# A change to a kernel

A Trainium2 kernel in raw Bass. Each change is traced through the code before it is run; then its result is given, and at the end why.

## The inputs

From the reference program:

~~~python
kernel_name = 'mk_prb_d1_jaxref_r8_77c25b'
~~~

The reference program's inputs, by name, type and shape:

~~~text
L0_attn_source: float32 [32, 256, 128]
L0_attn_Wq: float32 [16, 128, 64]
L0_attn_bq: float32 [16, 64]
L0_attn_Wk: float32 [16, 128, 64]
L0_attn_bk: float32 [16, 64]
L0_attn_Wv: float32 [16, 128, 64]
L0_attn_bv: float32 [16, 64]
L0_attn_Wc: float32 [1024, 128]
L0_attn_bc: float32 [128]
L0_ffn_gate_w: float32 [8, 128]
L0_ffn_gate_b: float32 [8]
L0_ffn_w1: float32 [8, 256, 128]
L0_ffn_b1: float32 [8, 256]
L0_ffn_w3: float32 [8, 256, 128]
L0_ffn_b3: float32 [8, 256]
L0_ffn_w2: float32 [8, 128, 128]
L0_ffn_b2: float32 [8, 128]
L0_ffn_sw1: float32 [256, 128]
L0_ffn_sb1: float32 [256]
L0_ffn_sw3: float32 [256, 128]
L0_ffn_sb3: float32 [256]
L0_ffn_sw2: float32 [128, 128]
L0_ffn_sb2: float32 [128]
~~~

## The kernel

This version passes the check below. Parts that the changes do not touch are left out, as marked.

~~~python
from contextlib import ExitStack
import numpy as np
import concourse.bass as bass
from concourse import mybir
ALU = mybir.AluOpType
ACT = mybir.ActivationFunctionType
AX = mybir.AxisListType
F32 = mybir.dt.float32
F32R = mybir.dt.float32r
I32 = mybir.dt.int32
U32 = mybir.dt.uint32
P = 128
H, DK = 16, 64
PAIRS = H // 2
STEPS = PAIRS
E = 8
NE = E + 1
LIMIT = 7.0
ALPHA = 1.702
EPS = 1e-5
MASKED = -1e30
GROUP = 4
XS = 3
HALVES = 2
FIRST_R, END_R = 6, 30
R_PER_SEQ = STEPS - 2
def is_int(v):
    return isinstance(v, int)
def units_before(b):
    if is_int(b) and b <= FIRST_R:
        return 2 * b
    if is_int(b) and b > END_R:
        return 2 * FIRST_R + STEPS * (END_R - FIRST_R) + 2 * (b - END_R)
    return STEPS * b - (STEPS - 2) * FIRST_R
def adds_before(b):
    if is_int(b):
        if b <= FIRST_R:
            return max(b - 1, 0)
        n = FIRST_R - 1 + 1 + 3
        if b <= END_R:
            return n + 7 * (b - FIRST_R - 1)
        n += 7 * (END_R - FIRST_R - 1) + 4
        return n + (b - END_R - 1)
    return 7 * b + (FIRST_R + 3 - 7 * (FIRST_R + 1))
def add_index_of_seq(b):
    late = 3 if not is_int(b) or FIRST_R <= b < END_R else 0
    return adds_before(b + 1) + late
def add_index_of_tile(b, j):
    if j >= 3:
        return adds_before(b + 1) + j - 3
    late = 0 if is_int(b) and b == FIRST_R else 3
    return adds_before(b) + late + 1 + j
# ... lines 53 to 57 left out
        there = not is_int(b) or 0 <= b < end
        self.shared = there and s < 2
        self.routed = there and s >= 2 and routing
        self.there = self.shared or self.routed
# ... lines 62 to 67 left out
def build(nc, source, Wq, bq, Wk, bk, Wv, bv, Wc, bc, gate_w, gate_b, w1, b1, w3, b3, w2, b2,
          sw1, sb1, sw3, sb3, sw2, sb2, out):
    B, L, D = source.shape
    assert D == P and L == 2 * P
    KT = L // P
    TILES = B * KT
    TOKENS = TILES * P
    GROUPS = TILES // GROUP
    HT = TILES // HALVES
    RT = 2 * HT + E
    assert RT * HALVES == R_PER_SEQ * (END_R - FIRST_R)
    SCALE = float(DK) ** -0.5
    QCOLS = [L - P * kt for kt in range(KT)]
    QOFF = [sum(QCOLS[:kt]) for kt in range(KT)]
    SW = sum(QCOLS)
    HALF_SEQS = B // HALVES
    SCATTERS = 4
    SCATTERS_LATE = 9
    SCATTER_STEPS = -(-2 * HT // SCATTERS)
    STATS_FIRST = 3
    STATS_PARTS = [slice(0, 2 * GROUP * STATS_FIRST), slice(2 * GROUP * STATS_FIRST, TILES)]
    SMALL, CONSTS = 7, 7
    RT_CHOSEN, RT_COUNTED, RT_STEPS = 25, 37, 52
    x_rows = source.rearrange("b l d -> (b l) d")
    out_rows = out.rearrange("b l d -> (b l) d")
    xnT_dram = nc.dram_tensor("xnT_dram", (B, P, 2 * L), F32).ap()
    xn_dram = nc.dram_tensor("xn_dram", (TOKENS + P, P), F32).ap()
    sum_dram = nc.dram_tensor("sum_dram", (TOKENS + P, P), F32).ap()
    bias_dram = nc.dram_tensor("bias_dram", (NE, 2, 2 * P), F32).ap()
    slots_dram = [nc.dram_tensor(f"slots_dram{h}", (P * RT, 2), I32).ap() for h in range(HALVES)]
    ctx = ExitStack()
    with ctx:
        def sb(name, shape, dt=F32):
            return ctx.enter_context(nc.sbuf_tensor(name, shape, dt))
        def ps(name):
            return ctx.enter_context(nc.psum_tensor(name, [P, 512], F32))
        def sem(name):
            return ctx.enter_context(nc.semaphore(name))
        ident = sb("ident", [P, P])
# ... lines 107 to 109 left out
        before = sb("before", [P, P], F32R)
# ... lines 111 to 170 left out
        xu = sb("xu", [P, 2, P])
        xuT = [sb(f"xuT{part}", [P, 2, P], F32R) for part in range(2)]
# ... lines 173 to 181 left out
        p_qk, p_v, p_s0, p_s1, p_o, p_acc, p_h, p_t = [ps(n) for n in
            ("p_qk", "p_v", "p_s0", "p_s1", "p_o", "p_acc", "p_h", "p_t")]
# ... lines 184 to 241 left out
        heads_ready = sem("heads_ready")
# ... lines 243 to 247 left out
        xuT_done = sem("xuT_done")
        xuT_hi = sem("xuT_hi")
        xuT_lo = sem("xuT_lo")
# ... lines 251 to 258 left out
        aT_done = sem("aT_done")
        aT_ready = sem("aT_ready")
# ... lines 261 to 264 left out
        def apart(eng):
            eng.sem_inc(waits_apart, 1)
        def unit(b, s):
            return Unit(b, s, B)
        def group_at(b, s, late):
            if not is_int(b):
                return None
            k = STEPS * b + s - late
            g = k // 2 + 1
            return g if k >= 0 and k % 2 == 0 and g < GROUPS else None
        def half_at(b, s, late):
            if not is_int(b):
                return None
            for h in range(HALVES):
                if STEPS * b + s == 2 * (GROUPS // HALVES * (h + 1) - 2) + 3 + late:
                    return h
            return None
        def w13_raw(e):
            return raw[:, 3 if e == E else 2 + e % 2, 0:4 * P].rearrange("p (w u d) -> p w u d", w=2, u=2)
        w2_raw = raw[:, 0, :].rearrange("p (e f) -> p e f", e=E)
        sw2_raw, gate_raw = raw_first[:, 0, :], raw_first[0:E, 1, :]
        def stats_at(b, s):
            k = STEPS * b + s if is_int(b) else 0
            return STATS_FIRST + k // 2 if k % 2 and k // 2 < GROUPS // 2 - STATS_FIRST else None
        w13_steps = (3, 4, 6, 11, 12, 14, 19, 20)
        def w13_at(b, s):
            return w13_steps.index(STEPS * b + s) if is_int(b) and STEPS * b + s in w13_steps else None
        def w2_at(b, s):
            return b if is_int(b) and b < E // 4 and s == 2 else None
        weight_of_slot = slot[:, :, 1:2].bitcast(F32)
        def normalise(eng, g):
            eng.wait_ge(rstd_done, 2 if g < 2 * STATS_FIRST else 4)
            eng.wait_ge(xg_in[g % 2], 16 * (g // 2 + 1))
            for t in range(GROUP):
                n = g * GROUP + t
                ins = eng.tensor_scalar(xg[:, g % 2, t, :], xg[:, g % 2, t, :], moments[:, n, 0:1], rstd[:, n:n + 1],
                                        ALU.subtract, ALU.mult)
            ins.then_inc(xn_done[g > 0], 1)
        block = ctx.enter_context(nc.Block())
        def main_loop(eng, sequence):
            for i in range(FIRST_R // 2 + 1):
                for par in range(2):
                    sequence(i, par)
            with eng.Fori(FIRST_R // 2 + 1, END_R // 2) as i:
                for par in range(2):
                    sequence(i, par)
            for i in range(END_R // 2, B // 2):
                for par in range(2):
                    sequence(i, par)
        @block.sync
        def _(sp):
            def load_x(g):
                sp.dma_start(xg[:, g % 2], x_rows[g * GROUP * P:(g + 1) * GROUP * P].rearrange("(t p) d -> p t d", p=P)).then_inc(xg_in[g % 2], 16)
            load_x(0)
            raw13, raw2 = bias13_raw, bias2[0]
            for w, (routed, shared) in enumerate(((b1, sb1), (b3, sb3))):
                sp.dma_start(raw13[w * NE:w * NE + E, :], routed).then_inc(bias_raw_in, 16)
                sp.dma_start(raw13[w * NE + E:w * NE + NE, :], shared.rearrange("(a f) -> a f", a=1)).then_inc(bias_raw_in, 16)
            sp.dma_start(raw2[0:E, :], b2).then_inc(bias_raw_in, 16)
# ... lines 324 to 326 left out
            def load_w13(e):
                for w, (routed, shared) in enumerate(((w1, sw1), (w3, sw3))):
                    src = routed[e] if e < E else shared
                    sp.dma_start(w13_raw(e)[:, w], src.rearrange("(u p) d -> p u d", p=P)).then_inc(raw_13_in[1 if e == E else e % 2], 16)
            load_w13(E)
            sp.dma_start(sw2_raw, sw2).then_inc(first_raw_in, 16)
# ... lines 333 to 344 left out
            def spread_bias(e0, e1):
                src = bias_dram[e0:e1].rearrange("e w f -> (e w f)").rearrange("(a n) -> a n", a=1)
                sp.dma_start(b13[:, e0 * 4 * P:e1 * 4 * P], src.to_broadcast([P, (e1 - e0) * 4 * P])).then_inc(b13_in[e0 == 0], 16)
# ... lines 348 to 357 left out
            def store_xn(g):
                sp.wait_ge(xn_done[g > 0], max(g, 1))
                sp.dma_start(xn_dram[g * GROUP * P:(g + 1) * GROUP * P].rearrange("(t p) d -> p t d", p=P), xg[:, g % 2]).then_inc(xn_stored[g % 2], 16)
            def store_xnT(g):
                sp.wait_ge(xnT_lo, g + 1)
                for part in range(2):
                    n = GROUP // KT
                    dst = xnT_dram[g * n:(g + 1) * n].rearrange("s p (a l) -> p s a l", a=2)[:, :, part]
                    sp.dma_start(dst, xnT[part][:, g % 2].bitcast(F32).rearrange("p (s l) -> p s l", l=L)).then_inc(xnT_stored[g % 2], 16)
            def load_seq(b, par):
                sp.dma_start(xT[par][:, :, :].bitcast(F32).rearrange("p a l -> p (a l)"),
                             xnT_dram[bass.ds(b, 1)].rearrange("s p n -> (s p) n")).then_inc(xT_in[par], 16)
            def copy_out(lo, hi):
                def rows(t):
                    return t[lo:hi].rearrange("(a r) d -> a (r d)", a=P)
                sp.dma_start(rows(out_rows), rows(sum_dram)).then_inc(out_stored, 16)
            def load_slots(h):
                sp.wait_ge(scattered[h], 16 * 2 * HT)
                sp.dma_start(slots[:, h * RT:(h + 1) * RT, :].rearrange("p j c -> p (j c)"),
                             slots_dram[h].rearrange("(p j) c -> p (j c)", p=P)).then_inc(slots_in[h], 16)
# ... lines 378 to 384 left out
            def init_sum(k):
                lo, hi = k * TOKENS // 4, (k + 1) * TOKENS // 4
                sp.dma_start(sum_dram[lo:hi].rearrange("(a r) d -> a (r d)", a=P), x_rows[lo:hi].rearrange("(a r) d -> a (r d)", a=P)).then_inc(sum_init, 16)
# ... lines 388 to 414 left out
            def reload(i0, i1):
                with sp.Fori(i0, i1) as i:
                    for par in range(2):
                        sp.wait_ge(v_proj, PAIRS // 2 * (2 * i + par + 1))
                        apart(sp)
                        load_seq(2 * i + par + 2, par)
# ... lines 421 to 435 left out
        def _(pool):
            pool.memset(b2r[:, :].bitcast(F32), 0.0).then_inc(zeroed, 1)
            pool.memset(ident[:, :], 0.0).then_inc(zeroed, 1)
            pool.memset(mask[:, :], 0.0).then_inc(zeroed, 1)
            pool.memset(before_f[:, :], 1.0).then_inc(zeroed, 1)
# ... lines 441 to 456 left out
            def scatter_slots(h, part, first):
                if part == 0:
                    pool.wait_ge(slots_init, 16 * HALVES)
                    pool.wait_ge(rt, RT_STEPS * (h + 1))
                late = max(part - first, 0)
                n0 = (part - late) * SCATTERS + late * SCATTERS // 2
                n1 = n0 + (SCATTERS // 2 if part >= first else SCATTERS)
                for n in range(n0, min(n1, 2 * HT)):
                    c, t = divmod(n, HT)
                    pool.indirect_dma_start(
                        out=slots_dram[h][:, :], out_offset=bass.IndirectOffsetOnAxis(ap=slot_row[:, h, c, t:t + 1], axis=0),
                        in_=pairs[:, h, c, t, :], in_offset=None).then_inc(scattered[h], 16)
            def gather(u):
# ... lines 470 to 476 left out
                if not is_int(u.r) or u.r >= 2:
                    pool.wait_ge(xuT_done, u.r - 1)
                    apart(pool)
                pool.wait_ge(slot_ready, u.r + 1)
# ... lines 481 to 483 left out
            def before_add(n):
                if is_int(n) and n == 0:
                    pool.wait_ge(sum_init, 16 * 6)
                else:
                    pool.wait_ge(added, 16 * n)
                    apart(pool)
            def add_tile(u):
                pool.wait_ge(yu_ready, u.r + 1)
                apart(pool)
                before_add(add_index_of_tile(u.b, u.j))
                pool.indirect_dma_start(out=sum_dram[:, :], out_offset=bass.IndirectOffsetOnAxis(ap=slot[:, u.j, 0:1].bitcast(U32), axis=0),
                                        in_=yu[:, u.q, :], in_offset=None, compute_op=ALU.add).then_inc(added, 16)
            def add_seq(b, par):
                pool.wait_ge(y_ready, b + 1)
                apart(pool)
                before_add(add_index_of_seq(b))
                pool.dma_start(sum_dram[bass.ds(b * L, L)].rearrange("(t p) d -> p t d", p=P), yout[par][:, :, :],
                               accum_op=ALU.add).then_inc(added, 16)
            def sequence(i, par):
                b = 2 * i + par
                for s in range(STEPS):
                    g = group_at(b, s, 0)
                    if g is not None:
                        normalise(pool, g)
                    nxt = unit(b, s + 2)
                    if s + 2 < STEPS and nxt.routed:
                        gather(nxt)
                    u = unit(b, s - 3)
                    if u.routed:
                        add_tile(u)
                    if s == 3 and not (is_int(b) and b == 0):
                        add_seq(b - 1, 1 - par)
                    for part in range(2 * SCATTER_STEPS):
                        h = half_at(b, s, SCATTERS_LATE + part)
                        if h is not None:
                            scatter_slots(h, part, STEPS * (FIRST_R - b) - s + part)
            main_loop(pool, sequence)
            add_seq(B - 1, 1)
        @block.scalar
        def _(act):
            def load_stats(g):
                if g >= XS:
                    act.wait_ge(stats_done, g - XS + 1)
                act.dma_start(xs[:, g % XS], x_rows[g * 2 * GROUP * P:(g + 1) * 2 * GROUP * P].rearrange("(t p) d -> p t d", p=P)).then_inc(xs_in[g % XS], 16)
            def split_w13(e, bank):
                act.wait_ge(wT_done, 1 if e == E else e + 2)
                for w in range(2):
                    ins = act.activation(w13[0][:, (4 * e + 2 * w) * P:(4 * e + 2 * w + 2) * P].rearrange("p (two j) -> p two j", two=2),
                                         bank[:, 2 * P * w:2 * P * (w + 1)].rearrange("p (j two) -> p two j", two=2), ACT.Copy)
                ins.then_inc(wT_hi, 1)
            def halve_w2(e, n, bank, k):
                act.wait_ge(w2T_done, k)
                act.activation(w2T[:, e * P:(e + n) * P], bank[:, 0:n * P], ACT.Copy, scale=0.5).then_inc(w2T_ready, 1)
            def take_root(part):
                act.wait_ge(moments_done, part + 1)
                cols = STATS_PARTS[part]
                act.activation(rstd[:, cols], rstd[:, cols], ACT.Sqrt).then_inc(std_done, 1)
# ... lines 541 to 544 left out
            for i in range(3):
                act.activation(wqkv[0][:, i, :], raw[:, i, :], ACT.Copy).then_inc(qkv_hi, 1)
            split_w13(E, p_s[0])
            halve_w2(E, 1, p_h, 1)
            act.activation(gateT[0][:, :], p_h[:, P:P + E], ACT.Copy).then_inc(gate_hi, 1)
            def split_xnT(g):
                act.wait_ge(xnT_done, g + 1)
                if g >= 2:
                    act.wait_ge(xnT_stored[g % 2], 32 * (g // 2))
                act.activation(xnT[0][:, g % 2, :], p_t[:, :], ACT.Copy).then_inc(xnT_hi, 1)
            def copy_logits(g):
                act.wait_ge(gate_done, g + 1)
                act.activation(logits[:, g * GROUP:(g + 1) * GROUP, :].rearrange("p t e -> p (t e)"), p_t[:, 0:GROUP * E],
                               ACT.Copy).then_inc(logits_ready, 1)
            def qk_evac(b, p):
                act.wait_ge(qk_proj, PAIRS * b + p + 1)
                for j in range(2):
                    ins = act.activation(qk[:, p % 2, j, :], p_qk[:, j * L:(j + 1) * L], ACT.Identity, bias=bqk[:, j, p:p + 1])
                ins.then_inc(qk_ready, 1)
            def exps(b, p, hh):
                if hh == 0 and not (is_int(b) and b == 0 and p < 2):
                    act.wait_ge(av_done, PAIRS * b + p - 1)
                act.wait_ge(masked, 2 * (PAIRS * b + p) + hh + 1)
                for kt in range(KT):
                    cols = slice(QOFF[kt], QOFF[kt] + QCOLS[kt])
                    ins = act.activation(probs[:, p % 2, hh, cols], masked_s[:, p % 2, hh, cols], ACT.Exp,
                                         bias=neg_max[:, p % 2, hh, kt:kt + 1], scale=-1.0,
                                         accum_out=denom[:, p % 2, kt, hh:hh + 1])
                ins.then_inc(probs_ready, 1)
            def heads_evac(b, p):
                act.wait_ge(av_done, PAIRS * b + p + 1)
                if not (is_int(b) and b == 0 and p < 2):
                    act.wait_ge(wc_done, PAIRS * b + p - 1)
                act.activation(headsT[:, p % 2, :], p_o[:, 0:L], ACT.Copy).then_inc(heads_ready, 1)
            def split_xu(u):
                act.wait_ge(xuT_done, u.r + 1)
                act.activation(xuT[0][:, u.q, :], p_o[:, L:L + P], ACT.Copy).then_inc(xuT_hi, 1)
            def tanh(u):
                act.wait_ge(g_ready, u.n + 1)
                act.activation(th[:, u.q, :], gmin[:, u.q, :], ACT.Tanh, scale=ALPHA / 2).then_inc(tanh_done, 1)
            def evac_aT(u):
                act.wait_ge(aT_done, u.n + 1)
                act.activation(aT[:, u.q, :], p_t[:, P:2 * P], ACT.Copy).then_inc(aT_ready, 1)
            def weigh(u):
                act.wait_ge(yu_done, u.r + 1)
                if not is_int(u.r) or u.r >= 2:
                    b, j = (u.b, u.j - 2) if u.j >= 2 else (u.b - 1, u.j + R_PER_SEQ - 2)
                    act.wait_ge(added, 16 * (add_index_of_tile(b, j) + 1))
                act.activation(yu[:, u.q, :], p_t[:, 2 * P:3 * P], ACT.Copy, scale=weight_of_slot[:, u.j, :]).then_inc(yu_ready, 1)
            def sequence(i, par):
                b = 2 * i + par
                for s in range(STEPS):
                    if s + 1 < PAIRS:
                        qk_evac(b, s + 1)
                    elif not (is_int(b) and b == B - 1):
                        qk_evac(b + 1, 0)
                    exps(b, s, 0)
                    if unit(b, s - 1).there:
                        evac_aT(unit(b, s - 1))
                    if not (is_int(b) and b == 0 and s == 0):
                        heads_evac(*((b, s - 1) if s else (b - 1, PAIRS - 1)))
                    if w13_at(b, s) is not None:
                        split_w13(w13_at(b, s), p_h)
                    if w2_at(b, s) is not None:
                        halve_w2(4 * w2_at(b, s), 4, p_h, w2_at(b, s) + 2)
                    exps(b, s, 1)
                    if unit(b, s).there:
                        tanh(unit(b, s))
                    u = unit(b, s + 1)
                    if s + 1 < STEPS and u.routed:
                        split_xu(u)
                    if unit(b, s - 2).routed:
                        weigh(unit(b, s - 2))
                    g = group_at(b, s, 1)
                    if g is not None:
                        split_xnT(g)
                    g = group_at(b, s, 2)
                    if g is not None:
                        copy_logits(g)
                    g = stats_at(b, s)
# ... lines 625 to 631 left out
                        act.activation(score[:, :, :], score[:, :, :], ACT.Exp).then_inc(gate_exp, 1)
            split_xnT(0)
            act.wait_ge(xnT_hi, 1)
            for par in range(2):
                act.activation(xT[par][:, 0, :], xnT[0][:, 0, par * L:(par + 1) * L].bitcast(F32), ACT.Copy).then_inc(first_xT, 1)
            act.wait_ge(small_in, 16 * SMALL)
            qk_evac(0, 0)
            copy_logits(0)
            main_loop(act, sequence)
            heads_evac(B - 1, PAIRS - 1)
        @block.tensor
        def _(pe):
            def three(dst, stat, mov, start, stop, **kw):
                pe.matmul(dst, stat[0], mov[0], start=start, stop=False, **kw)
                pe.matmul(dst, stat[1], mov[0], start=False, stop=False, **kw)
                return pe.matmul(dst, stat[0], mov[1], start=False, stop=stop, **kw)
            def turn_w13(e, bank):
                if e < E:
                    pe.wait_ge(wT_lo, e + 1)
                pe.wait_ge(raw_13_in[1 if e == E else e % 2], 32 if e == E else 32 * (e // 2 + 1 + e % 2))
                for w in range(2):
                    for u in range(2):
                        ins = pe.transpose(bank[:, (2 * w + u) * P:(2 * w + u + 1) * P], w13_raw(e)[:, w, u, :], ident[:, :])
                ins.then_inc(wT_done, 1)
            def turn_w2(k):
                pe.wait_ge(raw_w2_in, 16)
                for e in range(4):
                    ins = pe.transpose(p_h[:, e * P:(e + 1) * P], w2_raw[:, 4 * k + e, :], ident[:, :])
                ins.then_inc(w2T_done, 1)
            pe.wait_ge(consts, 3)
            turn_w13(E, p_s[0])
            pe.wait_ge(first_raw_in, 32)
            pe.transpose(p_h[:, 0:P], sw2_raw, ident[:, :])
            pe.transpose(p_h[:, P:P + E], gate_raw, ident[0:E, 0:E]).then_inc(w2T_done, 1)
            def wait_turned(b, s):
                if STEPS * b + s >= 1:
                    pe.wait_ge(aT_ready, units_before(b) + min(s, 2))
            def turn_xn(g, b, s):
                pe.wait_ge(xn_done[g > 0], max(g, 1))
                if g >= 1:
                    pe.wait_ge(logits_ready, g)
                wait_turned(b, s)
                for t in range(GROUP):
                    ins = pe.transpose(p_t[:, t * P:(t + 1) * P], xg[:, g % 2, t, :], ident[:, :])
                ins.then_inc(xnT_done, 1)
            def gate(g, b, s):
                pe.wait_ge(xnT_lo, g + 1)
                wait_turned(b, s)
                for t in range(GROUP):
                    cols = slice(t * P, (t + 1) * P)
                    ins = three(p_t[:, t * E:(t + 1) * E], [xnT[k][:, g % 2, cols] for k in range(2)],
                                [gateT[k][:, :] for k in range(2)], start=True, stop=True, skip_group_check=True)
                ins.then_inc(gate_done, 1)
            def count_tokens(h, b):
                pe.wait_ge(h_biased, units_before(b + 1))
                pe.wait_ge(wT_lo, NE)
                pe.wait_ge(rt, RT_STEPS * h + RT_CHOSEN)
                m = chosen[:, :, :].rearrange("p t e -> p (t e)")
                pe.matmul(p_h[:, 0:HT * E], before[:, :], m, start=True, stop=True, skip_group_check=True)
                pe.matmul(p_h[:, HT * E:2 * HT * E], ones[:, :], m, start=True, stop=True, skip_group_check=True).then_inc(counted, 1)
            def turn_xu(u, b, s):
                pe.wait_ge(xu_in[u.j % 2], 16 * ((u.r - u.j % 2) // 2 + 1) if is_int(u.r) else 8 * (u.r - u.j % 2) + 16)
                pe.wait_ge(heads_ready, PAIRS * b + s)
                pe.transpose(p_o[:, L:L + P], xu[:, u.j % 2, :], ident[:, :]).then_inc(xuT_done, 1)
            def unit_in(u, par):
                if not (is_int(u.n) and u.n == 0):
                    pe.wait_ge(h_biased, u.n)
                if u.tt == 0 and is_int(u.b) and 0 < u.b <= 3:
                    pe.wait_ge(wT_lo, sum(k < STEPS * u.b for k in w13_steps) + 1)
                for h in range(HALVES):
                    if u.tt == 0 and is_int(u.b) and h in [half_at(u.b - 1, s, 6) for s in range(2, STEPS)]:
                        pe.wait_ge(rt, RT_STEPS * h + RT_COUNTED)
                if u.shared:
                    stat = [xT[par][:, k, u.tt * P:(u.tt + 1) * P] for k in range(2)]
                    w = [w[:, E * 4 * P:] for w in w13]
                else:
                    pe.wait_ge(xuT_lo, u.r + 1)
                    stat = [xuT[k][:, u.q, :] for k in range(2)]
                    at = bass.ds(expert[u.j] * (4 * P), 4 * P)
                    w = [w[:, at] for w in w13]
                three(p_h[:, :], stat, w, start=True, stop=True).then_inc(h_done, 1)
            def unit_turn(u, b, s):
                pe.wait_ge(a_ready, u.n + 1)
                g = group_at(b, s, 2)
                if g is not None:
                    pe.wait_ge(xnT_lo, g + 1)
                g = group_at(b, s, 3)
                if g is not None:
                    pe.wait_ge(logits_ready, g + 1)
                if unit(b, s - 3).routed:
                    pe.wait_ge(yu_ready, unit(b, s - 3).r + 1)
                pe.transpose(p_t[:, P:2 * P], act_a[:, u.q, :], ident[:, :]).then_inc(aT_done, 1)
            def unit_out(u, b, s):
                pe.wait_ge(aT_ready, u.n + 1)
                nxt = unit(b, s - 1)
                if nxt.there:
                    pe.wait_ge(aT_ready, nxt.n + 1)
                if u.shared:
                    pe.matmul(p_acc[:, u.tt * P:(u.tt + 1) * P], aT[:, u.q, :], w2T[:, E * P:], start=False, stop=False,
                              skip_group_check=True)
                else:
                    at = bass.ds(expert[u.j] * P, P)
                    dst = p_t[:, 2 * P:3 * P]
                    pe.matmul(dst, aT[:, u.q, :], w2T[:, at], start=True, stop=False, skip_group_check=True)
                    pe.matmul(dst, ones2[:, :], b2r[:, at], start=False, stop=True, skip_group_check=True).then_inc(yu_done, 1)
            def project_qk(b, p, par):
                if p == 0:
                    if is_int(b) and b < 2:
                        pe.wait_ge(first_xT, 4)
                    else:
                        pe.wait_ge(xT_in[par], 16 * ((b - par) // 2) if is_int(b) else 8 * (b - par))
                if not (is_int(b) and b == 0 and p == 0):
                    pe.wait_ge(qk_ready, PAIRS * b + p)
                for j in range(2):
                    ins = three(p_qk[:, j * L:(j + 1) * L], [w[:, j, p * P:(p + 1) * P] for w in wqkv],
                                [xT[par][:, k, :] for k in range(2)], start=True, stop=True)
                ins.then_inc(qk_proj, 1)
            def scores(b, p):
                pe.wait_ge(qk_ready, PAIRS * b + p + 1)
                if not (is_int(b) and b == 0 and p == 0):
                    pe.wait_ge(masked, 2 * (PAIRS * b + p))
                for kt in range(KT):
                    for hh in range(2):
                        rows = slice(DK * hh, DK * (hh + 1))
                        ins = pe.matmul(p_s[hh][:, QOFF[kt]:QOFF[kt] + QCOLS[kt]],
                                        qk[rows, p % 2, 1, kt * P:(kt + 1) * P], qk[rows, p % 2, 0, kt * P:L],
                                        start=True, stop=True, skip_group_check=True)
                        if kt == KT - 1:
                            ins.then_inc(scores_done, 1)
            def project_v(b, g, par):
                if not (is_int(b) and b == 0 and g == 0):
                    pe.wait_ge(v_biased, PAIRS // 2 * b + g)
                cols = slice(g * 2 * P, (g + 1) * 2 * P)
                for kt in range(KT):
                    dst = p_v[:, kt * 2 * P:(kt + 1) * 2 * P]
                    ins = three(dst, [xT[par][:, k, kt * P:(kt + 1) * P] for k in range(2)],
                                [w[:, 2, cols] for w in wqkv], start=True, stop=True)
                ins.then_inc(v_proj, 1)
            def values(b, p, turned):
                pe.wait_ge(v_scaled, PAIRS * b + p + 1)
                if turned and turned.routed:
                    pe.wait_ge(xuT_lo, turned.r + 1)
                if not (is_int(b) and b == 0 and p == 0):
                    pe.wait_ge(heads_ready, PAIRS * b + p)
                for kt in range(KT):
                    for hh in range(2):
                        rows = slice(DK * hh, DK * (hh + 1))
                        ins = pe.matmul(p_o[rows, kt * P:L], vs[:, p % 2, kt, rows],
                                        probs[:, p % 2, hh, QOFF[kt]:QOFF[kt] + QCOLS[kt]],
                                        start=(kt == 0), stop=(kt == KT - 1), skip_group_check=True)
                ins.then_inc(av_done, 1)
            def out_projection(b, p):
                pe.wait_ge(heads_ready, PAIRS * b + p + 1)
                if p == 0 and not (is_int(b) and b == 0):
                    pe.wait_ge(y_ready, b)
                for tt in range(KT):
                    ins = pe.matmul(p_acc[:, tt * P:(tt + 1) * P], headsT[:, p % 2, tt * P:(tt + 1) * P], wc[:, p, :],
                                    start=(p == 0 and tt == 0), stop=False, skip_group_check=True)
                ins.then_inc(wc_done, 1)
            def pair_before(b, s, late):
                if s >= late:
                    return b, s - late
                return None if is_int(b) and b == 0 else (b - 1, s - late + PAIRS)
            expert = [None] * R_PER_SEQ
            def load_expert(r, j):
                expert[j] = pe.value_load(tile_expert[0:1, bass.ds(r, 1)], min_val=0, max_val=E - 1)
            def sequence(i, par):
                b = 2 * i + par
                r0 = R_PER_SEQ * (b - FIRST_R)
                for s in range(STEPS):
                    scores(b, s)
                    h = half_at(b, s, 6)
                    if h is not None:
                        count_tokens(h, b)
                    u, out_u, nxt = unit(b, s), unit(b, s - 2), unit(b, s + 1)
                    if s + 1 == STEPS or not nxt.routed:
                        nxt = None
                    if u.routed:
                        if is_int(u.r) and u.r % RT == 0:
                            pe.wait_ge(rt, RT_STEPS * (u.r // RT + 1))
                        load_expert(u.r, u.j)
                    if out_u.routed and s < 2:
                        load_expert(out_u.r, out_u.j)
                    if pair_before(b, s, 1):
                        values(*pair_before(b, s, 1), u)
                    if unit(b, s - 1).there:
                        unit_turn(unit(b, s - 1), b, s)
                    if u.there:
                        unit_in(u, par)
                    if w2_at(b, s) is not None:
                        pe.wait_ge(h_biased, units_before(b + 1))
                        turn_w2(w2_at(b, s))
                    if w13_at(b, s) is not None:
                        pe.wait_ge(w2T_ready, min(b, 1) + 2)
                        turn_w13(w13_at(b, s), p_h)
                    if s + 2 < PAIRS:
                        project_qk(b, s + 2, par)
                    elif not (is_int(b) and b == B - 1):
                        project_qk(b + 1, s + 2 - PAIRS, 1 - par)
                    if s % 2 and s + 1 < STEPS:
                        project_v(b, (s + 1) // 2, par)
                    elif s % 2 and not (is_int(b) and b == B - 1):
                        project_v(b + 1, 0, 1 - par)
                    if pair_before(b, s, 2):
                        out_projection(*pair_before(b, s, 2))
                    if nxt:
                        turn_xu(nxt, b, s)
                    if out_u.there:
                        unit_out(out_u, b, s)
                    g = group_at(b, s, 1)
                    if g is not None:
                        turn_xn(g, b, s)
                    g = group_at(b, s, 2)
                    if g is not None:
                        gate(g, b, s)
            turn_xn(0, 0, 0)
            pe.wait_ge(weights_ready, 2)
            project_qk(0, 0, 0)
            project_v(0, 0, 0)
            project_qk(0, 1, 0)
            pe.wait_ge(weights_ready, 3)
            gate(0, 0, 0)
            pe.wait_ge(bias_in, 16 * 2)
            pe.wait_ge(small_in, 16 * SMALL)
            main_loop(pe, sequence)
            out_projection(B - 1, PAIRS - 2)
            values(B - 1, PAIRS - 1, None)
            out_projection(B - 1, PAIRS - 1)
        @block.vector
        def _(dve):
            dve.memset(zeros[:, :], 0.0).then_inc(zeroed_dve, 1)
            dve.memset(ones2[:, :].bitcast(F32), 0.0).then_inc(zeroed_dve, 1)
            dve.wait_ge(zeroed_dve, 2)
            for row in (0, 32):
                dve.memset(ones2[row:row + 1, :].bitcast(F32), 1.0)
            dve.memset(ones[:, :].bitcast(F32), 1.0)
# ... lines 868 to 875 left out
            dve.wait_ge(bias_hi, 1)
            dve.tensor_tensor(bias2[2][:, :], bias2[0][:, :], bias2[1][:, :].bitcast(F32), ALU.subtract).then_inc(bias_lo, 1)
            dve.wait_ge(consts, 3)
            dve.tensor_copy(before[:, :], before_f[:, :])
            def statistics(g):
                dve.wait_ge(xs_in[g % XS], 16 * (g // XS + 1))
                for t in range(2 * GROUP):
                    ins = dve.bn_stats(stats[:, g % XS, t, :], xs[:, g % XS, t, :])
                ins.then_inc(stats_done, 1)
                dve.wait_ge(stats_done, g + 1)
                for t in range(2 * GROUP):
                    ins = dve.bn_aggr(moments[:, 2 * GROUP * g + t, :], stats[:, g % XS, t, :])
                return ins
            def add_eps(part):
                dve.wait_ge(rstd_done, 2 * part + 1)
                cols = STATS_PARTS[part]
                dve.tensor_scalar(rstd[:, cols], moments[:, cols, 1], EPS, None, ALU.add).then_inc(moments_done, 1)
            def invert_std(part):
                dve.wait_ge(std_done, part + 1)
                cols = STATS_PARTS[part]
                dve.reciprocal(rstd[:, cols], rstd[:, cols]).then_inc(rstd_done, 1)
                dve.wait_ge(rstd_done, 2 * part + 2)
            def split_w13(e, bank):
                dve.wait_ge(wT_hi, 1 if e == E else e + 2)
                for w in range(2):
                    def halves(t):
                        return t[:, (4 * e + 2 * w) * P:(4 * e + 2 * w + 2) * P].rearrange("p (two j) -> p two j", two=2)
                    ins = dve.tensor_tensor(halves(w13[1]), bank[:, 2 * P * w:2 * P * (w + 1)].rearrange("p (j two) -> p two j", two=2),
                                            halves(w13[0]).bitcast(F32), ALU.subtract)
                ins.then_inc(wT_lo, 1)
            for g in range(STATS_FIRST):
# ... lines 907 to 911 left out
            for i in range(3):
                dve.wait_ge(qkv_hi, i + 1)
                ins = dve.tensor_tensor(wqkv[1][:, i, :], raw[:, i, :], wqkv[0][:, i, :].bitcast(F32), ALU.subtract)
            ins.then_inc(weights_ready, 1)
            def split_xnT(g):
                dve.wait_ge(xnT_hi, g + 1)
                if g >= 2:
                    dve.wait_ge(xnT_stored[g % 2], 32 * (g // 2))
                dve.tensor_tensor(xnT[1][:, g % 2, :], p_t[:, :], xnT[0][:, g % 2, :].bitcast(F32), ALU.subtract).then_inc(xnT_lo, 1)
            k = [0]
            def then(ins):
                k[0] += 1
                ins.then_inc(rt, 1)
                dve.wait_ge(rt, k[0])
            def over_experts(t):
                return t[:, :].unsqueeze(2).to_broadcast([P, HT, E])
            def subtract_max(h):
                lg = logits[:, h * HT:(h + 1) * HT, :]
                dve.wait_ge(logits_ready, GROUPS // HALVES * (h + 1))
                then(dve.tensor_reduce(red[0][:, :], lg, AX.X, ALU.max))
                dve.tensor_tensor(score[:, :, :], lg, over_experts(red[0]), ALU.subtract).then_inc(gate_sub, 1)
            def gate_softmax(h):
                dve.wait_ge(consts, CONSTS)
                dve.wait_ge(gate_exp, h + 1)
                then(dve.tensor_reduce(red[0][:, :], score[:, :, :], AX.X, ALU.add))
                then(dve.reciprocal(red[1][:, :], red[0][:, :]))
                then(dve.tensor_tensor(score[:, :, :], score[:, :, :], over_experts(red[1]), ALU.mult))
                then(dve.tensor_tensor(ranked[:, :, :], score[:, :, :], gate_bb[:, :].unsqueeze(1).to_broadcast([P, HT, E]), ALU.add))
# ... lines 940 to 953 left out
            def choose_first(h):
                choose(h, 0)
            def choose_second(h):
                choose(h, 1)
                then(dve.tensor_tensor(chosen[:, :, :], hit[0][:, :, :], hit[1][:, :, :], ALU.add))
                assert k[0] == RT_STEPS * h + RT_CHOSEN, k[0]
            def place(h):
# ... lines 961 to 968 left out
                then(dve.tensor_tensor_scan(per_e[2][:, :], per_e[1][:, :], per_e[0][:, :], 0.0, ALU.mult, ALU.add))
                then(dve.tensor_tensor(per_e[3][:, :], per_e[2][:, :], per_e[0][:, :], ALU.subtract))
                then(dve.tensor_scalar(per_e[3][:, :], per_e[3][:, :], float(P), None, ALU.mult))
                then(dve.tensor_tensor(upto[:, :, :], upto[:, :, :], count[:, :, :], ALU.subtract))
                then(dve.tensor_tensor(upto[:, :, :], upto[:, :, :], per_e[3][:, :].unsqueeze(2).to_broadcast([P, E, HT]), ALU.add))
                then(dve.tensor_tensor(ranked[:, :, :], p_h[:, 0:HT * E].rearrange("p (t e) -> p t e", e=E),
                                       upto[:, :, :].rearrange("p e t -> p t e"), ALU.add))
                assert k[0] == RT_STEPS * h + RT_COUNTED, k[0]
            def place_choice(h, c):
                then(dve.tensor_tensor(scratch[:, :, :], hit[c][:, :, :], ranked[:, :, :], ALU.mult))
                then(dve.tensor_reduce(slot_f[0][:, :], scratch[:, :, :], AX.X, ALU.add))
                then(dve.tensor_copy(slot_i[0][:, :], slot_f[0][:, :]))
                then(dve.tensor_single_scalar(slot_i[1][:, :], slot_i[0][:, :], P - 1, ALU.bitwise_and))
                then(dve.tensor_single_scalar(slot_i[2][:, :], slot_i[0][:, :], 7, ALU.arith_shift_right))
                then(dve.scalar_tensor_tensor(out=slot_row[:, h, c, :], in0=slot_i[1][:, :], scalar=float(RT), in1=slot_i[2][:, :],
                                              op0=ALU.mult, op1=ALU.add))
            def place_first(h):
                place_choice(h, 0)
            def place_second(h):
                place_choice(h, 1)
                then(dve.tensor_tensor(end_cmp[:, :, :], tile_no[:, :].unsqueeze(2).to_broadcast([P, RT, E]),
                                       per_e[2][:, :].unsqueeze(1).to_broadcast([P, RT, E]), ALU.is_ge))
                then(dve.tensor_reduce(tile_e[:, :], end_cmp[:, :, :], AX.X, ALU.add))
                then(dve.tensor_scalar(tile_expert[:, h * RT:(h + 1) * RT], tile_e[:, :], float(E - 1), None, ALU.min))
                assert k[0] == RT_STEPS * (h + 1), k[0]
# ... lines 994 to 1007 left out
            def bias_values(b, g):
                if not (is_int(b) and b == 0 and g == 0):
                    dve.wait_ge(v_scaled, PAIRS * b + 2 * g)
                dve.wait_ge(v_proj, PAIRS // 2 * b + g + 1)
                dve.tensor_tensor(vb[:, :, :], p_v[:, :].rearrange("p (t n) -> p t n", t=KT),
                                  bv_bb[:, g * 2 * P:(g + 1) * 2 * P].unsqueeze(1).to_broadcast([P, KT, 2 * P]), ALU.add).then_inc(v_biased, 1)
            def invert_denom(b, p):
                dve.wait_ge(probs_ready, 2 * (PAIRS * b + p) + 2)
                dve.reciprocal(rdenom[:, p % 2], denom[:, p % 2]).then_inc(rdenom_done, 1)
            def scale_values(b, p):
                dve.wait_ge(rdenom_done, PAIRS * b + p + 1)
                dve.wait_ge(v_biased, PAIRS // 2 * b + p // 2 + 1)
                if not (is_int(b) and b == 0 and p < 2):
                    dve.wait_ge(av_done, PAIRS * b + p - 1)
                dve.tensor_tensor(vs[:, p % 2].rearrange("p t (h k) -> p t h k", h=2),
                                  vb[:, :, :].rearrange("p t (h k) -> p t h k", h=4)[:, :, 2 * (p % 2):2 * (p % 2) + 2, :],
                                  rdenom[:, p % 2].unsqueeze(3).to_broadcast([P, KT, 2, DK]), ALU.mult).then_inc(v_scaled, 1)
            def split_xu(u):
                dve.wait_ge(xuT_hi, u.r + 1)
                dve.tensor_tensor(xuT[1][:, u.q, :], p_o[:, L:L + P], xuT[0][:, u.q, :].bitcast(F32), ALU.subtract).then_inc(xuT_lo, 1)
            def unit_product(u, expert):
                at = slice(E * 4 * P, NE * 4 * P) if u.shared else bass.ds(expert * (4 * P), 4 * P)
                if not (is_int(u.n) and u.n == 0):
                    dve.wait_ge(hgl_done, u.n)
                dve.wait_ge(h_done, u.n + 1)
                dve.tensor_tensor(hb[:, :], p_h[:, :], b13[:, at], ALU.add).then_inc(h_biased, 1)
                dve.wait_ge(h_biased, u.n + 1)
                dve.tensor_tensor(hgl[:, u.q, :], hb[:, 2 * P:4 * P], hb[:, 0:2 * P], ALU.mult).then_inc(hgl_done, 1)
            def unit_clip(u):
                dve.wait_ge(hgl_done, u.n + 1)
                dve.tensor_scalar(gmin[:, u.q, :], hgl[:, u.q, 0:P], LIMIT, None, ALU.min).then_inc(g_ready, 1)
                dve.tensor_scalar(lclip[:, u.q, :], hgl[:, u.q, P:2 * P], LIMIT, -LIMIT, ALU.min, ALU.max).then_inc(l_ready, 1)
            def unit_gate(u):
                dve.wait_ge(tanh_done, u.n + 1)
                dve.scalar_tensor_tensor(out=tg[:, u.q, :], in0=th[:, u.q, :], scalar=1.0, in1=gmin[:, u.q, :],
                                         op0=ALU.add, op1=ALU.mult).then_inc(tg_done, 1)
            def unit_linear(u):
                dve.wait_ge(tg_done, u.n + 1)
                if not (is_int(u.n) and u.n < 2):
                    dve.wait_ge(aT_done, u.n - 1)
                dve.scalar_tensor_tensor(out=act_a[:, u.q, :], in0=lclip[:, u.q, :], scalar=1.0, in1=tg[:, u.q, :],
                                         op0=ALU.add, op1=ALU.mult).then_inc(a_ready, 1)
            def finish(b, par):
                dve.wait_ge(wc_done, PAIRS * (b + 1))
                if not (is_int(b) and b < 2):
                    dve.wait_ge(added, 16 * (add_index_of_seq(b - 2) + 1))
                dve.tensor_tensor(yout[par][:, :, :], p_acc[:, 0:L].rearrange("p (t d) -> p t d", t=KT),
                                  out_bias[:, 2, :].unsqueeze(1).to_broadcast([P, KT, P]), ALU.add).then_inc(y_ready, 1)
            def sequence(i, par):
                b = 2 * i + par
                for s in range(STEPS):
# ... lines 1059 to 1069 left out
                    if stats_at(b, s - 1) == GROUPS // 2 - 1:
                        invert_std(1)
                    u = unit(b, s)
                    expert = None
                    if u.routed:
                        if is_int(u.r) and u.r % RT == 0:
                            dve.wait_ge(rt, RT_STEPS * (u.r // RT + 1))
                        if is_int(u.r) and u.r == 0:
                            dve.wait_ge(b13_in[1], 16)
                        expert = dve.value_load(tile_expert[0:1, bass.ds(u.r, 1)], min_val=0, max_val=E - 1)
                    for late, stage in enumerate(routing_stages):
                        h = half_at(b, s, late)
                        if h is not None and stage:
                            stage(h)
                    if w13_at(b, s) is not None:
                        split_w13(w13_at(b, s), p_h)
                    if u.there:
                        unit_product(u, expert)
                    invert_denom(b, s)
                    if u.there:
                        unit_clip(u)
                    scale_values(b, s)
                    if u.there:
                        unit_gate(u)
                    if s + 1 < STEPS and unit(b, s + 1).routed:
                        split_xu(unit(b, s + 1))
                    if u.there:
                        unit_linear(u)
                    g = group_at(b, s, 1)
                    if g is not None:
                        split_xnT(g)
            split_xnT(0)
            dve.wait_ge(xnT_lo, 1)
            for par in range(2):
                dve.tensor_copy(xT[par][:, 1, :], xnT[1][:, 0, par * L:(par + 1) * L].bitcast(F32)).then_inc(first_xT, 1)
            split_w13(E, p_s[0])
            dve.wait_ge(gate_hi, 1)
            dve.tensor_tensor(gateT[1][:, :], p_h[:, P:P + E], gateT[0][:, :].bitcast(F32), ALU.subtract).then_inc(weights_ready, 1)
            dve.wait_ge(small_in, 16 * SMALL)
            dve.tensor_tensor(out_bias[:, 2, :], out_bias[:, 0, :], out_bias[:, 1, :], ALU.add)
# ... lines 1110 to 1112 left out
_INS = ["source", "Wq", "bq", "Wk", "bk", "Wv", "bv", "Wc", "bc"], ["gate_w", "gate_b", "w1", "b1", "w3", "b3", "w2", "b2",
        "sw1", "sb1", "sw3", "sb3", "sw2", "sb2"]
def kernel(**inputs):
    import numpy as np
    import concourse.bacc as bacc
    from concourse.bass_utils import run_bass_kernel_spmd
    nc = bacc.Bacc("TRN2", target_bir_lowering=False, num_devices=1)
    names = [f"L0_attn_{n}" for n in _INS[0]] + [f"L0_ffn_{n}" for n in _INS[1]]
    arrays = {f"in_{n}": np.ascontiguousarray(inputs[n]) for n in names}
    args = [nc.dram_tensor(n, a.shape, F32, kind="ExternalInput").ap() for n, a in arrays.items()]
    out = nc.dram_tensor("out_0", arrays["in_L0_attn_source"].shape, F32, kind="ExternalOutput").ap()
    build(nc, *args, out)
    return run_bass_kernel_spmd(nc, [arrays], core_ids=[0]).results[0]["out_0"]
~~~

## The check

Each version is built for the chip and then run in the instruction-level simulator with its race detector on. The run must end, and the outputs must be finite and agree with the reference within bounds. A version can fail by a data race, a semaphore race, a deadlock, NaN or inf, wrong values, a read of memory that it has not written, or a refusal by the build. The simulator fills memory that was never written with NaN and refuses most reads of bytes that still belong to an earlier tile.

## Change 1, to the kernel above

~~~diff
--- before.py
+++ after.py
@@ -578,7 +578,7 @@
                 act.activation(headsT[:, p % 2, :], p_o[:, 0:L], ACT.Copy).then_inc(heads_ready, 1)
             def split_xu(u):
                 act.wait_ge(xuT_done, u.r + 1)
-                act.activation(xuT[0][:, u.q, :], p_o[:, L:L + P], ACT.Copy).then_inc(xuT_hi, 1)
+                act.activation(xuT[0][:, u.q, :], p_t[:, 3 * P:4 * P], ACT.Copy).then_inc(xuT_hi, 1)
             def tanh(u):
                 act.wait_ge(g_ready, u.n + 1)
                 act.activation(th[:, u.q, :], gmin[:, u.q, :], ACT.Tanh, scale=ALPHA / 2).then_inc(tanh_done, 1)
@@ -598,11 +598,11 @@
                         qk_evac(b, s + 1)
                     elif not (is_int(b) and b == B - 1):
                         qk_evac(b + 1, 0)
+                    if not (is_int(b) and b == 0 and s < 2):
+                        heads_evac(*((b, s - 2) if s >= 2 else (b - 1, s - 2 + PAIRS)))
                     exps(b, s, 0)
                     if unit(b, s - 1).there:
                         evac_aT(unit(b, s - 1))
-                    if not (is_int(b) and b == 0 and s == 0):
-                        heads_evac(*((b, s - 1) if s else (b - 1, PAIRS - 1)))
                     if w13_at(b, s) is not None:
                         split_w13(w13_at(b, s), p_h)
                     if w2_at(b, s) is not None:
@@ -638,6 +638,7 @@
             qk_evac(0, 0)
             copy_logits(0)
             main_loop(act, sequence)
+            heads_evac(B - 1, PAIRS - 2)
             heads_evac(B - 1, PAIRS - 1)
         @block.tensor
         def _(pe):
@@ -691,8 +692,9 @@
                 pe.matmul(p_h[:, HT * E:2 * HT * E], ones[:, :], m, start=True, stop=True, skip_group_check=True).then_inc(counted, 1)
             def turn_xu(u, b, s):
                 pe.wait_ge(xu_in[u.j % 2], 16 * ((u.r - u.j % 2) // 2 + 1) if is_int(u.r) else 8 * (u.r - u.j % 2) + 16)
-                pe.wait_ge(heads_ready, PAIRS * b + s)
-                pe.transpose(p_o[:, L:L + P], xu[:, u.j % 2, :], ident[:, :]).then_inc(xuT_done, 1)
+                if not (is_int(u.r) and u.r == 0):
+                    pe.wait_ge(xuT_lo, u.r)
+                pe.transpose(p_t[:, 3 * P:4 * P], xu[:, u.j % 2, :], ident[:, :]).then_inc(xuT_done, 1)
             def unit_in(u, par):
                 if not (is_int(u.n) and u.n == 0):
                     pe.wait_ge(h_biased, u.n)
@@ -767,10 +769,8 @@
                     ins = three(dst, [xT[par][:, k, kt * P:(kt + 1) * P] for k in range(2)],
                                 [w[:, 2, cols] for w in wqkv], start=True, stop=True)
                 ins.then_inc(v_proj, 1)
-            def values(b, p, turned):
+            def values(b, p):
                 pe.wait_ge(v_scaled, PAIRS * b + p + 1)
-                if turned and turned.routed:
-                    pe.wait_ge(xuT_lo, turned.r + 1)
                 if not (is_int(b) and b == 0 and p == 0):
                     pe.wait_ge(heads_ready, PAIRS * b + p)
                 for kt in range(KT):
@@ -812,10 +812,6 @@
                         load_expert(u.r, u.j)
                     if out_u.routed and s < 2:
                         load_expert(out_u.r, out_u.j)
-                    if pair_before(b, s, 1):
-                        values(*pair_before(b, s, 1), u)
-                    if unit(b, s - 1).there:
-                        unit_turn(unit(b, s - 1), b, s)
                     if u.there:
                         unit_in(u, par)
                     if w2_at(b, s) is not None:
@@ -828,6 +824,8 @@
                         project_qk(b, s + 2, par)
                     elif not (is_int(b) and b == B - 1):
                         project_qk(b + 1, s + 2 - PAIRS, 1 - par)
+                    if unit(b, s - 1).there:
+                        unit_turn(unit(b, s - 1), b, s)
                     if s % 2 and s + 1 < STEPS:
                         project_v(b, (s + 1) // 2, par)
                     elif s % 2 and not (is_int(b) and b == B - 1):
@@ -838,6 +836,8 @@
                         turn_xu(nxt, b, s)
                     if out_u.there:
                         unit_out(out_u, b, s)
+                    if pair_before(b, s, 1):
+                        values(*pair_before(b, s, 1))
                     g = group_at(b, s, 1)
                     if g is not None:
                         turn_xn(g, b, s)
@@ -855,7 +855,7 @@
             pe.wait_ge(small_in, 16 * SMALL)
             main_loop(pe, sequence)
             out_projection(B - 1, PAIRS - 2)
-            values(B - 1, PAIRS - 1, None)
+            values(B - 1, PAIRS - 1)
             out_projection(B - 1, PAIRS - 1)
         @block.vector
         def _(dve):
@@ -1024,7 +1024,7 @@
                                   rdenom[:, p % 2].unsqueeze(3).to_broadcast([P, KT, 2, DK]), ALU.mult).then_inc(v_scaled, 1)
             def split_xu(u):
                 dve.wait_ge(xuT_hi, u.r + 1)
-                dve.tensor_tensor(xuT[1][:, u.q, :], p_o[:, L:L + P], xuT[0][:, u.q, :].bitcast(F32), ALU.subtract).then_inc(xuT_lo, 1)
+                dve.tensor_tensor(xuT[1][:, u.q, :], p_t[:, 3 * P:4 * P], xuT[0][:, u.q, :].bitcast(F32), ALU.subtract).then_inc(xuT_lo, 1)
             def unit_product(u, expert):
                 at = slice(E * 4 * P, NE * 4 * P) if u.shared else bass.ds(expert * (4 * P), 4 * P)
                 if not (is_int(u.n) and u.n == 0):
~~~

### Trace

1. The diff, hunk by hunk.
 - ACT `split_xu`: source moves from `p_o[:, L:L+P]` to `p_t[:, 3P:4P]`.
 - ACT `sequence`: `heads_evac` moves before `exps(b, s, 0)` and handles pair s-2 instead of s-1; the tail gains `heads_evac(B-1, PAIRS-2)`.
 - PE `turn_xu`: destination becomes `p_t[:, 3P:4P]`; the `heads_ready >= PAIRS*b+s` wait goes, `xuT_lo >= u.r` arrives.
 - PE `values`: loses `turned` and its `xuT_lo` wait.
 - PE `sequence`: `values(b, s-1)` moves from before `unit_in` to after `unit_out`; `unit_turn` moves after `project_qk`.
 - PE tail: `values` call loses its argument.
 - DVE `split_xu`: source becomes `p_t[:, 3P:4P]`.

2. Order of ACT against PE for heads. In PE step s the new order is scores(s), unit_in(s), project_qk(s+2), unit_turn(s-1), project_v, out_projection(s-2), turn_xu(s+1), unit_out(s-2), values(s-1). `out_projection(b, s-2)` waits `heads_ready >= PAIRS*b + s-1`. ACT gives increment number PAIRS*b+s-1 in `heads_evac(b, s-2)` at its own step s, after `qk_evac(b, s+1)`. That evacuation needs `av_done >= PAIRS*b+s-1`, from values(s-2) at PE step s-1. It closes: values(s-2) is issued one step earlier.

3. Does `values(b, s-1)` close? It waits `v_scaled >= PAIRS*b+s` (DVE step s-1) and `heads_ready >= PAIRS*b+s-1`, from `heads_evac(s-2)`, which out_projection in the same PE step already awaited. p_o is then free. DVE `scale_values(s-1)` needs `probs_ready` of pair s-1 from ACT step s-1, and `av_done >= PAIRS*b+s-2`, values(s-3), PE step s-2. ACT `exps(b, s-1, 0)` waits `av_done >= PAIRS*b+s-2`, also values(s-3) from PE step s-2. PE step s-2 must therefore complete without ACT step s-1's exps.

4. Cycle search at one step, b=10, s=4. ACT step 4: `qk_evac(5)` needs project_qk(5), PE step 3. `heads_evac(2)` needs values(2), PE step 3 end. `exps(4,0)` needs `av_done >= 83`, values(2), met. `evac_aT(unit 3)` needs unit_turn(3) at PE step 4, after project_qk(6). project_qk(6) waits `qk_ready >= PAIRS*b+6`, that is qk_evac(5), at ACT step 4's start. unit_in(4) needs `h_biased >= u.n`, DVE step 3, and `xuT_lo >= u.r+1`, DVE step 3's split_xu(unit 4) after turn_xu(4) at PE step 3. So PE step 4 up to unit_turn needs only ACT's head of step 4.

5. PE step 3 end against ACT step 4. values(2) in PE step 3 follows unit_out(1), which waits `aT_ready >= u.n+1`, and with `nxt = unit(b, s-1)` = unit 2, `aT_ready >= unit2.n+1`. ACT gives that in step 3, `evac_aT(unit 2)`, after `exps(3,0)`. `exps(3,0)` needs av_done for values(1), PE step 2. `masked` for pair 3 needs scores(3), at the start of PE step 3. It closes. DVE `split_xu(4)` in step 3 needs xuT_hi from ACT `split_xu` in step 3, after tanh(unit 3), which follows `exps(3,1)`. tanh(3) needs `g_ready` from DVE step 3 unit_clip, after invert_denom(3), which needs probs_ready(3): ACT exps(3,1), before tanh. scale_values(3) waits `av_done >= PAIRS*b+2`, values(1), PE step 2. No loop.

6. `weigh(unit s-2)` on ACT step s needs yu_done from unit_out(s-2), PE step s, after turn_xu(s+1). turn_xu(s+1) waits xu_in and `xuT_lo >= u.r`, which is split_xu of unit s at step s-1 (or a prior sequence). xu_in is gathered at Pool step s-1 (`nxt = unit(b, s+2)`), whose printed wait `xuT_done >= u.r-1` names earlier turns. Pool step s `add_tile(unit s-3)` needs weigh from ACT step s-1. No loop. ACT split_xu(s+1) needs turn_xu(s+1), before unit_out; order agrees.

7. p_t's fourth quarter, columns 384 to 511: who else writes it? `turn_xn` writes t=3 into `3P:4P`, and split_xnT reads all of p_t. group_at covers g < GROUPS, g = k//2+1, k = 8b+s-late even. B from the shapes: RT*2 = 6*24 = 144, RT = 72, so 2*HT+8 = 72, HT = 32, TILES = 64, B = 32, GROUPS = 16. The last group is g = 15 at k = 28, b = 3. Routed units start at b = 6 by `FIRST_R`. The two uses never meet in time, subject to the `routing` flag in the partly omitted `__init__`.

8. Bank conflicts on p_t: it is one bank over all quadrants, and the Trainium skill's page "PSUM — Partial Sum Buffer" states that any two of PE write, ACT and DVE access at once in a bank × quadrant collide, disjoint columns too. So every PE write to p_t must be ordered against ACT evac_aT, ACT split_xu, ACT weigh and DVE split_xu.
 PE writes in step s: unit_turn(s-1), turn_xu(s+1), unit_out(s-2).
 - unit_turn(s-1) against split_xu(unit s) on ACT/DVE from step s-1: PE unit_in(s) waits `xuT_lo >= u.r+1` earlier in the step for a routed unit, covering both reads. For s=0, 1 nothing was turned just before (units 0, 1 are shared), and unit 7's split was awaited in step 7. Against weigh(s-3): `yu_ready >= unit(s-3).r+1` is waited. For s=0 and 1, unit(b, negative) is not printed in full: whether it maps to the previous sequence is in omitted lines; the uses `unit(b, s-3)` with `add_tile` and `weigh` at `unit(b, s-2)` suggest it does, since units 6, 7 have no other place.
 - turn_xu(s+1) against evac_aT(unit s-1): that ACT read follows unit_turn(s-1) in the same step. Nothing between them in PE waits for aT_ready of unit s-1 by name: project_v waits v_biased, out_projection waits `heads_ready >= PAIRS*b+s-1`. In the new ACT order `heads_evac(s-2)` is before `evac_aT(s-1)`, so heads_ready does not imply it. The aT_ready wait sits in unit_out, after turn_xu.

9. Question: does another wait in turn_xu cover evac_aT? `xuT_lo >= u.r` is the split of the previous routed unit s, from DVE step s-1. `xu_in` comes from Pool. Gather waits `xuT_done >= u.r-1` and slot_ready; neither depends on evac_aT of unit s-1. project_v at odd s waits v_biased, DVE's earlier bias_values, which needs v_proj and v_scaled. None reaches ACT step s's evac_aT. So at b=10, s=4: unit_turn(3) writes p_t[128:256] and raises aT_done; ACT reads those columns while PE goes on to transpose unit 5's rows into p_t[384:512], the same bank and all four quadrants. The columns differ but the bank is one.

10. In the old code turn_xu wrote p_o, and its `heads_ready >= PAIRS*b+s` came after evac_aT on ACT, so it needed no such cover. At even s only out_projection's two matmuls lie between unit_turn and turn_xu, and all their waits can be met early, so the transpose follows closely while ACT may still be at evac_aT (itself behind exps(s,0)).

11. Remaining places. turn_xu against weigh(s-3) is covered by unit_turn's `yu_ready`. unit_out(s-2) against ACT split_xu(s+1): unit_out writes p_t[256:384] directly after turn_xu(s+1) raises xuT_done, and waits only aT_ready; ACT and DVE then read p_t[384:512] with nothing holding unit_out back. This is a second unordered pair in the bank. Neither involves the same bytes, so values would be right but the bank is shared.

12. Weighing. No cycle appeared, and operand rules hold: the transpose writes 128 fp32 columns in one bank. Two unordered bank accesses were found: turn_xu(s+1) against evac_aT(s-1), and unit_out(s-2) against split_xu(s+1). Both recur for every routed step with the neighbours present. The forecast is a PSUM bank conflict, counted as a data race, first met when b=6 routing starts.

Verdict before the run: it fails with a data race (chance of passing: 13 in 100).

### Result

The version failed with a data race.

~~~text
PsumBankConflict: PSUM bank conflict (core 0): Activation READ(p_t) and the earlier PE WRITE(p_t) both use PSUM bank 7, partitions 0-31, and nothing orders them: the earlier instruction is PE instruction #1330 and engine Activation is only synchronized with PE instructions through #1321.
Prior Instruction I-5329 :  PE Matmult wait:S[xu_in0]>=16 out=[dt.float32@p_t_set+384:[[512, 128], [1, 128]]] in=[dt.float32@ident_set:[[128, 128], [1, 128]], dt.float32@xu_set:[[256, 128], [1, 128]]] start_tensor_calc=True stop_tensor_calc=True is_transpose=True tile_size=(128, 128) tile_position=(0, 0)  update:S[xuT_done]++1
Current Instruction I-2337 : ACT Activation wait:S[aT_done]>=13 out=[dt.float32@aT_set:[[256, 128], [1, 128]]] in=[dt.float32@p_t_set+128:[[512, 128], [1, 128]], 0, 1, 0] func=ActivationFunctionType.Copy  update:S[aT_ready]++1
~~~

## Trying a fix

Step 9 found this pair: `turn_xu`, PE #1330 into `p_t` column 384, against `evac_aT` at `aT_done>=13`, Activation synchronized only through #1321. The transpose needs `aT_ready` first. Step 11's `unit_out` pair needs `xuT_lo` before its `p_t` matmuls, which also orders `weigh` after DVE's read.

~~~diff
--- before.py
+++ after.py
@@ -693,4 +693,5 @@
             def turn_xu(u, b, s):
                 pe.wait_ge(xu_in[u.j % 2], 16 * ((u.r - u.j % 2) // 2 + 1) if is_int(u.r) else 8 * (u.r - u.j % 2) + 16)
+                pe.wait_ge(aT_ready, unit(b, s - 1).n + 1)
                 if not (is_int(u.r) and u.r == 0):
                     pe.wait_ge(xuT_lo, u.r)
@@ -734,4 +735,7 @@
                 else:
                     at = bass.ds(expert[u.j] * P, P)
+                    turned = unit(b, s + 1)
+                    if s + 1 < STEPS and turned.routed:
+                        pe.wait_ge(xuT_lo, turned.r + 1)
                     dst = p_t[:, 2 * P:3 * P]
                     pe.matmul(dst, aT[:, u.q, :], w2T[:, at], start=True, stop=False, skip_group_check=True)
~~~

The transpose now follows `evac_aT(s-1)`, and the routed output follows both reads of unit s+1. The following `unit_turn` already waits for `yu_ready` and comes after `unit_in`'s `xuT_lo`. The new risk is a deadlock: PE waits mid-step for DVE's `split_xu(s+1)`, which must need nothing PE issues later. The printed stages satisfy this; the left-out masking lines likely handle pair s in step s. Passing is likely. Chance of passing: 84 in 100.

The patched version passed the check.

The patched version passed (it was not run on a chip), which confirms the missing `aT_ready` order and that the masking lines, guessed at in the forecast, cause no deadlock. The `xuT_lo` hunk was not tested alone. The patch cures the fault and keeps `p_o` free for `values`. It gives up the overlap of the transpose with `evac_aT`, and of a routed `unit_out` with `split_xu`.

## Why change 1 failed

The rule comes from the message and the PSUM page: engines using one bank × quadrant need an order between them, whatever the columns. Before the change the transpose went to `p_o`, and its `heads_ready` wait followed `evac_aT`. A chip is exposed too: the page measures TensorE-write against ScalarE-read raising `PSUM_COLLISION`, the reader mostly getting wrong data, where the two overlap (not run).

The trace in hindsight. Step 9 decided it. Its example was b = 10, s = 4; the run met the same pair at b = 6, s = 1, as step 12 placed it.

Step 11 is false in "values would be right": the PSUM page measures wrong data for colliding readers, disjoint columns included.

Its second pair, `unit_out` against `split_xu`, was not reported. It stands in the failing code; the patched version orders it by the `xuT_lo` wait before the routed matmuls. Steps 8 and 11 weighed only PE writes. In the failing code a routed `weigh(s-2)` on ACT and `split_xu(s+1)` on DVE also read the bank with no order between them, and the page counts two such reads as a collision; the same wait orders them.

Step 7 leaned on the `routing` flag and step 8 on negative `unit` indices, both in partly omitted lines; step 9 used the partly printed `gather`. The reported pair settles that nothing there ordered it.

To carry over. When a PE result moves into a PSUM bank that other engines use, check that each access by another engine in the same quadrants, at other columns too, is ordered against the new write. Check in the same way that the reads of the new result are ordered against the accesses of every other engine, PE's later writes included. Check also which reads a removed wait on another semaphore covered through the reader's instruction order.
